# A change to a kernel

A Trainium2 kernel in raw Bass. Each change is traced through the code before it is run; then its result is given, and at the end why.

## The inputs

From the reference program:

~~~python
kernel_name = 'mk_gnn_preln_d4_gnn_r64_d0ae34'
~~~

The reference program's inputs, by name, type and shape:

~~~text
x: float32 [50000, 64]
src: int32 [25000]
dst: int32 [25000]
edge_attr_32: float32 [25000, 32]
edge_type_32: int32 [25000]
L0_gnn_w_m1: float32 [160, 128]
L0_gnn_b_m1: float32 [128]
L0_gnn_w_m2: float32 [128, 128]
L0_gnn_b_m2: float32 [128]
L0_gnn_w_u1: float32 [192, 128]
L0_gnn_b_u1: float32 [128]
L0_gnn_w_u2: float32 [128, 64]
L0_gnn_b_u2: float32 [64]
L1_gnn_basis: float32 [30, 64, 64]
L1_gnn_coeff: float32 [32, 30]
L1_gnn_self_weight: float32 [64, 64]
L1_gnn_bias: float32 [64]
L3_gnn_W: float32 [64, 64]
L3_gnn_b: float32 [64]
L3_gnn_gamma: float32 [64]
L3_gnn_beta: float32 [64]
~~~

## The kernel

This version passes the check below. Parts that the changes do not touch are left out, as marked.

~~~python
from contextlib import ExitStack
import concourse.bass as bass
from concourse import mybir
from concourse.alu_op_type import AluOpType as ALU
ACT = mybir.ActivationFunctionType
F32 = mybir.dt.float32
BF16 = mybir.dt.bfloat16
I32 = mybir.dt.int32
AX = mybir.AxisListType
P = 128
NODES = 50000
EDGES = 25000
D = 64
# ... lines 14 to 17 left out
TG = 4
GS = TG * P
EG = -(-EDGES // GS)
SLOTS = EG * GS
ET = SLOTS // P
PAD = SLOTS - EDGES
ROWS = ET // 2
FAR = 65536
NP = 125
NPP = NODES // NP
NG = 8
DG = NPP // NG
HALF = NG // 2 * NP
SUM_ROWS = -(-(NODES + GS) // P) * P
CLEAR = SUM_ROWS // P * (D + 1) // 25
TINY = 1e-30
LN_EPS = 1e-5
COUNT_CHUNK = SLOTS // 7
class Group:
# ... lines 37 to 46 left out
    def half(self):
# ... lines 48 to 51 left out
    def within(self, count):
        return not isinstance(self.pair, int) or 0 <= self.off < count
    def from_first(self):
        return not isinstance(self.pair, int) or self.off >= 1
    def from_second(self):
        return not isinstance(self.pair, int) or self.off >= 2
def rounds(eng, groups, skew, step):
    first = (skew + 3) // 2 * 2
    last = groups // 2 * 2
    for r in range(first):
        step(Group(0, r))
    with eng.Fori(first // 2, last // 2) as pair:
        step(Group(pair, 0))
        step(Group(pair, 1))
    for r in range(last, groups + skew):
        step(Group(0, r))
def center_rows(vec, done, n, rows, total, centered):
    vec.tensor_reduce(total, rows, AX.X, ALU.add).then_inc(done, 1)
    vec.wait_ge(done, n + 1)
    vec.scalar_tensor_tensor(out=centered, in0=rows, scalar=float(D),
                             in1=total.unsqueeze(2).to_broadcast(list(centered.shape)),
                             op0=ALU.mult, op1=ALU.subtract).then_inc(done, 1)
def scale_rows(vec, done, centered, inverse, out, relu=True):
    scale = inverse.unsqueeze(2).to_broadcast(list(out.shape))
    if relu:
        vec.scalar_tensor_tensor(out=out, in0=centered, scalar=0.0, in1=scale,
                                 op0=ALU.max, op1=ALU.mult).then_inc(done, 1)
# ... lines 79 to 82 left out
def build(nc, x, src, dst, attr, etype, w_m1, b_m1, w_m2, b_m2, w_u1, b_u1, w_u2, b_u2,
# ... lines 84 to 102 left out
    k.x2_table = nc.dram_tensor("x2_table", [NODES, D], F32)
    k.sum_table = nc.dram_tensor("sum_table", [SUM_ROWS, D + 1], F32)
    with ExitStack() as ctx:
        def sb(name, shape, dt=F32, stack=ctx):
            return stack.enter_context(nc.sbuf_tensor(name, shape, dt))
        def sem(name, stack=ctx):
            return stack.enter_context(nc.semaphore(name))
        def pair_of_sems(name, stack=ctx):
            return [sem(name + "0", stack), sem(name + "1", stack)]
        k.sb, k.sem, k.pair_of_sems = sb, sem, pair_of_sems
        k.bank = [ctx.enter_context(nc.psum_tensor(f"bank{i}", [P, 512], F32)) for i in range(8)]
        k.slots = sb("slots", [P, 2 * ET * D])
        k.x_dst = k.slots[:, 0:ET * D].rearrange("p (t d) -> p t d", d=D)
        k.x_src = k.slots[:, ET * D:2 * ET * D].rearrange("p (t d) -> p t d", d=D)
        k.same = sb("same", [P, SLOTS], BF16)
# ... lines 118 to 124 stand in the diff
        k.ones_row = sb("ones_row", [1, P])
        k.eps_col = sb("eps_col", [P, 1])
# ... lines 127 to 141 left out
        k.gamma_b = sb("gamma_b", [P, D])
        k.beta_b = sb("beta_b", [P, D])
# ... lines 144 to 150 left out
def prepare(nc, k):
    with ExitStack() as ctx:
        def sb(name, shape, dt=F32):
            return k.sb(name, shape, dt, ctx)
        def sem(name):
            return k.sem(name, ctx)
# ... lines 157 to 196 left out
        copied = sem("copied")
# ... lines 198 to 224 left out
        with nc.Block() as block:
            @block.sync
            def _(sp):
# ... lines 228 to 300 left out
            def _(pool):
# ... lines 302 to 322 left out
            def _(pe):
                pe.wait_ge(coeff_in, 32)
                for c in range(8):
                    if c >= 4:
                        pe.wait_ge(rel_copied, c - 3)
                    pe.matmul(k.bank[c % 4][0:RELS, :], coeff[:, :], basis_t[:, c * 512:(c + 1) * 512],
                              start=True, stop=True).then_inc(rel_mm, 1)
                pe.wait_ge(order_v, 5)
                pe.matmul(k.bank[4][0:1, 0:1], falls_sum[:, :], ones_col[0:ROWS, :],
                          start=True, stop=True).then_inc(falls_added, 1)
                pe.wait_ge(consts, 5)
                pe.wait_ge(arrays_v, 10)
                for n, a in enumerate((src_in, gath, scat)):
                    for c in range(2):
                        pe.transpose(k.bank[5 + n][:, c * ROWS:(c + 1) * ROWS], a[:, c, :],
                                     k.ident[0:ROWS, 0:ROWS]).then_inc(turned, 1)
                for c in range(2):
                    pe.transpose(k.bank[5][:, (2 + c) * ROWS:(3 + c) * ROWS], srcf[:, c, :],
                                 k.ident[0:ROWS, 0:ROWS]).then_inc(turned, 1)
            @block.scalar
            def _(act):
                for c in range(8):
                    act.wait_ge(rel_mm, c + 1)
                    act.activation(rel[:, c * 512:(c + 1) * 512], k.bank[c % 4][0:RELS, :], ACT.Copy).then_inc(rel_copied, 1)
            @block.vector
            def _(vec):
# ... lines 349 to 374 left out
                with vec.If(unsorted > 0):
# ... lines 376 to 379 left out
                    with vec.Fori(0, ET) as t:
# ... lines 381 to 401 left out
                        vec.tensor_reduce(rank[:, :], counts[:, :], AX.X, ALU.add).then_inc(rank_v, 1)
# ... lines 403 to 413 left out
                vec.tensor_scalar(gath[:, :, :], cur[:, :, :], float(NODES - 1), None, ALU.min).then_inc(arrays_v, 1)
                vec.tensor_scalar(src_in[:, :, :], srcf[:, :, :], float(NODES - 1), None, ALU.min).then_inc(arrays_v, 1)
                vec.wait_ge(arrays_v, 9)
                vec.scalar_tensor_tensor(out=scat[:, :, :], in0=nxt[:, :, :], scalar=float(FAR), in1=cur[:, :, :],
                                         op0=ALU.mult, op1=ALU.add).then_inc(arrays_v, 1)
                vec.wait_ge(turned, 8)
                for n, a in enumerate((k.src_idx, k.dst_idx, k.last_idx)):
                    vec.tensor_copy(a[:, :], k.bank[5 + n][:, 0:ET]).then_inc(idx_ready, 1)
                vec.tensor_copy(k.src_key[:, :], k.bank[5][:, ET:2 * ET]).then_inc(idx_ready, 1)
                vec.wait_ge(idx_ready, 6)
def stage_index(pool, copied, g, ring, idx):
# ... lines 425 to 433 stand in the diff
    pool.sem_inc(settled, 1)
    for to, table, idx, ring in reads:
        stage_index(pool, copied, g, ring, idx)
    pool.wait_ge(copied, (g.n + 1) * len(reads))
    pool.sem_inc(settled, 1)
# ... lines 439 to 445 stand in the diff
    stage_index(pool, copied, g, ring, idx)
    pool.wait_ge(copied, g.n + 1)
# ... lines 448 to 454 stand in the diff
            return k.sb(name, [shape[0], 2] + shape[1:], dt, ctx)
        def sem(name):
            return k.sem(name, ctx)
        rows = two("rows", [NP, NG, D])
        cen0 = two("cen0", [NP, NG, D])
        res0 = two("res0", [NP, NG, D])
# ... lines 461 to 467 stand in the diff
        inverse = k.sb("inverse", [NP, 2, NG], F32, ctx)
        h0t = k.sb("h0t", [P, HALF], F32, ctx)
        h1t = k.sb("h1t", [P, HALF], F32, ctx)
        ut = k.sb("ut", [H, 2, HALF], F32, ctx)
        src_ring = k.sb("src_ring", [P, 2, TG], I32, ctx)
        dst_ring = k.sb("dst_ring", [P, 2, TG], I32, ctx)
        xs_ring = k.sb("xs_ring", [P, 2, TG, D], F32, ctx)
        xd_ring = k.sb("xd_ring", [P, 2, TG, D], F32, ctx)
        x_in = k.pair_of_sems("x_in", ctx)
        ln0, ln1, added2 = sem("ln0"), sem("ln1"), sem("added2")
# ... lines 478 to 483 left out
        pe_wait = sem("pe_wait")
        x1_out = k.pair_of_sems("x1_out", ctx)
        x2_out = k.pair_of_sems("x2_out", ctx)
        gathered = k.pair_of_sems("gathered", ctx)
        kept = k.pair_of_sems("kept", ctx)
        idx_copied = sem("idx_copied")
        pool_wait = sem("pool_wait")
        def nodes(a, g):
            return a.rearrange("(p j) d -> p j d", p=NP)[:, bass.ds(g.n * NG, NG), :]
        with nc.Block() as block:
            @block.sync
            def _(sp):
                def step(r):
                    g = r
                    if g.within(DG):
                        if g.from_second():
                            sp.wait_ge(ln0, (g - 2).n * 5 + 5)
                        sp.dma_start(rows[:, g.buf], nodes(k.x, g)).then_inc(x_in[g.buf], 16)
                    g = r - 2
                    if g.within(EG):
                        sp.wait_ge(gathered[g.buf], (g.half + 1) * (2 * TG * 16))
                        sp.dma_start(k.x_src[:, bass.ds(g.n * TG, TG), :], xs_ring[:, g.buf]).then_inc(kept[g.buf], 16)
                        sp.dma_start(k.x_dst[:, bass.ds(g.n * TG, TG), :], xd_ring[:, g.buf]).then_inc(kept[g.buf], 16)
                    g = r - 3
                    if g.within(DG):
                        sp.wait_ge(ln1, g.n * 5 + 1)
# ... lines 510 to 522 stand in the diff
                stage_index(pool, idx_copied, Group(0, 0), src_ring, k.src_idx)
                stage_index(pool, idx_copied, Group(0, 0), dst_ring, k.dst_idx)
                def gather(r, j):
                    for ring, index in ((xs_ring, src_ring), (xd_ring, dst_ring)):
                        gather_rows(pool, ring[:, r.buf, j, :], k.x, index[:, r.buf, j:j + 1]).then_inc(gathered[r.buf], 16)
                def step(r):
                    if r.from_second():
                        pool.wait_ge(kept[r.buf], r.half * 32)
                    pool.wait_ge(idx_copied, r.n * 2 + 2)
                    pool.sem_inc(pool_wait, 1)
                    gather(r, 0)
                    gather(r, 1)
                    if (r + 1).within(EG):
                        if r.from_first():
                            pool.wait_ge(gathered[(r + 1).buf], (r + 1).half * (2 * TG * 16))
                            pool.sem_inc(pool_wait, 1)
                        stage_index(pool, idx_copied, r + 1, src_ring, k.src_idx)
                        stage_index(pool, idx_copied, r + 1, dst_ring, k.dst_idx)
                    gather(r, 2)
                    gather(r, 3)
                rounds(pool, EG, 0, step)
            @block.vector
            def _(vec):
                def step(r):
                    g = r
                    if g.within(DG):
                        vec.wait_ge(x_in[g.buf], (g.half + 1) * 16)
                        if g.from_second():
                            vec.wait_ge(t0_done, (g - 2).n + 1)
                        center_rows(vec, ln0, g.n * 5, rows[:, g.buf], sums[:, 0, :], cen0[:, g.buf])
                    g = r - 4
# ... lines 554 to 570 stand in the diff
                        if g.from_second():
                            vec.wait_ge(t1_done, (g - 2).n + 1)
                        center_rows(vec, ln1, g.n * 5 + 1, res1[:, g.buf], sums[:, 1, :], cen1[:, g.buf])
                    live = [m for m in range(2) if (r - 2 * m).within(DG)]
                    if not live:
                        return
                    for m, ln, done in ((0, ln0, sq0_done), (1, ln1, sq1_done)):
                        if m in live:
                            vec.wait_ge(done, (r - 2 * m).n + 1)
                            vec.tensor_reduce(roots[:, m, :], squares[:, m], AX.X, ALU.add).then_inc(ln, 1)
                    vec.wait_ge(rooted, r.n + 1)
                    vec.reciprocal(inverse[:, live[0]:live[-1] + 1, :], roots[:, live[0]:live[-1] + 1, :]).then_inc(inverted, 1)
# ... lines 583 to 587 left out
                    if g.within(DG):
                        scale_rows(vec, ln0, cen0[:, g.buf], inverse[:, 0, :], cen0[:, g.buf])
                        vec.wait_ge(ln0, g.n * 5 + 4)
                        vec.tensor_tensor(res0[:, g.buf], rows[:, g.buf], cen0[:, g.buf], ALU.add).then_inc(ln0, 1)
                rounds(vec, DG, 4, step)
            @block.scalar
            def _(act):
# ... lines 595 to 633 left out
            def _(pe):
# ... lines 635 to 643 left out
                def step(r):
                    g = r - 1
                    if g.within(DG):
# ... lines 647 to 649 left out
                        pe.sem_inc(pe_wait, 1)
                        turn(g, cen0, 0, t0_done)
                    g = r - 3
                    if g.within(DG):
# ... lines 654 to 656 left out
                        pe.sem_inc(pe_wait, 1)
                        turn(g, cen1, 2, t1_done)
                    g = r - 1
                    if g.within(DG):
                        pe.wait_ge(h0t_done, g.n + 1)
                        for c in range(2):
                            if g.from_first():
                                pe.wait_ge(ut_done, g.n * 2 + c - 1)
                            pe.matmul(k.bank[4 + c][:, 0:HALF], k.wu1x[c * D:(c + 1) * D, :], h0t[c * D:(c + 1) * D, :],
                                      start=True, stop=True).then_inc(u1_done, 1)
                    g = r - 3
# ... lines 668 to 674 stand in the diff
                                           start=False, stop=True, skip_group_check=True)
                        mm.then_inc(self_done, 1)
                    g = r - 1
                    if g.within(DG):
                        pe.wait_ge(ut_done, g.n * 2 + 2)
                        if g.from_first():
                            pe.wait_ge(ln1, g.n * 5 - 4)
                        bias_first(6, k.bu2_row[:, :])
                        for j in range(NG):
                            at = j // 2 * NP
# ... lines 685 to 688 left out
def layer0(nc, k):
    with ExitStack() as ctx:
        def sb(name, shape, dt=F32):
            return k.sb(name, shape, dt, ctx)
        def sem(name):
            return k.sem(name, ctx)
# ... lines 695 to 699 left out
        stats = sb("l0_stats", [P, 3 * TG])
# ... lines 701 to 711 left out
        last_ring = sb("l0_last_ring", [P, 2, TG], I32)
        zeros = sb("l0_zeros", [P, CLEAR])
        attr_in = k.pair_of_sems("l0_attr_in", ctx)
        ln0, ln1 = sem("l0_ln0"), sem("l0_ln1")
# ... lines 716 to 723 left out
        pe_wait, pool_wait, idx_copied = sem("l0_pe_wait"), sem("l0_pool_wait"), sem("l0_idx_copied")
        scattered = k.pair_of_sems("l0_scattered", ctx)
        zeroed, cleared = sem("l0_zeroed"), sem("l0_cleared")
        sum_flat = k.sum_table[:, :].rearrange("n d -> (n d)").rearrange("(c p f) -> c p f", p=P, f=CLEAR)
        def x_dst(g):
            return k.x_dst[:, bass.ds(g.n * TG, TG), :]
        def x_src(g):
            return k.x_src[:, bass.ds(g.n * TG, TG), :]
        def spans(r):
            return (0 if r.within(EG) else 2 * TG), (3 * TG if (r - 3).within(EG) else 2 * TG)
        with nc.Block() as block:
            @block.sync
            def _(sp):
                def step(r):
                    if r.from_second():
                        sp.wait_ge(turned, (r - 2).n + 1)
                    sp.dma_start(attr[:, r.buf], k.attr_s[bass.ds(r.n * GS, GS), :].rearrange("(t p) c -> p t c", p=P)
                                 ).then_inc(attr_in[r.buf], 16)
                sp.wait_ge(zeroed, 1)
                for c in range(sum_flat.shape[0]):
                    sp.dma_start(sum_flat[c], zeros[:, :]).then_inc(cleared, 16)
                rounds(sp, EG, 0, step)
                sp.wait_ge(cleared, sum_flat.shape[0] * 16)
            @block.gpsimd
            def _(pool):
                def step(g):
                    scatter_group(pool, g, x1, ln1, g.n * 5 + 1, k.x1_table, k.last_idx, last_ring,
                                  idx_copied, scattered, pool_wait)
                rounds(pool, EG, 0, step)
                for b in range(2):
                    pool.wait_ge(scattered[b], (EG + 1 - b) // 2 * TG * 16)
            @block.vector
            def _(vec):
# ... lines 757 to 821 left out
            def _(act):
# ... lines 823 to 873 left out
            def _(pe):
# ... lines 875 to 940 left out
def layer1(nc, k):
    with ExitStack() as ctx:
        def sb(name, shape, dt=F32):
            return k.sb(name, shape, dt, ctx)
        def sem(name):
            return k.sem(name, ctx)
# ... lines 947 to 954 left out
        stats = sb("l1_stats", [P, TG])
# ... lines 956 to 963 left out
        x2 = sb("l1_x2", [P, 2, TG, D])
        src_ring = sb("l1_src_ring", [P, 2, TG], I32)
        last_ring = sb("l1_last_ring", [P, 2, TG], I32)
        wrel_in, types_in = sem("l1_wrel_in"), k.pair_of_sems("l1_types_in", ctx)
        gathered, scattered = k.pair_of_sems("l1_gathered", ctx), k.pair_of_sems("l1_scattered", ctx)
# ... lines 969 to 972 left out
        pe_wait, pool_wait = sem("l1_pe_wait"), sem("l1_pool_wait")
        src_copied, last_copied = sem("l1_src_copied"), sem("l1_last_copied")
        with nc.Block() as block:
            @block.sync
            def _(sp):
                sp.dma_start(wrel[:, :, :], k.rel_rows[:, :].rearrange("(k r) (i o) -> (r i) k o", r=2, o=D)).then_inc(wrel_in, 16)
                def step(r):
                    if r.from_second():
                        sp.wait_ge(z_made, (r - 1).n * PAIRS)
                    sp.dma_start(types[:, r.buf, :], k.type_row[bass.ds(r.n * GS, GS)].partition_broadcast(P)
                                 ).then_inc(types_in[r.buf], 16)
                rounds(sp, EG, 0, step)
            @block.gpsimd
            def _(pool):
                def step(r):
                    g = r
                    if g.within(EG):
                        if g.from_second():
                            pool.wait_ge(ln, (g - 2).n * 5 + 2)
                        gather_group(pool, g, ((xs[:, g.buf], k.x1_table, k.src_idx, src_ring),),
                                     src_copied, gathered, pool_wait)
                    g = r - 4
                    if g.within(EG):
                        scatter_group(pool, g, x2, updated, g.n * 5 + 5, k.x2_table, k.last_idx, last_ring,
                                      last_copied, scattered, pool_wait)
                rounds(pool, EG, 4, step)
                for b in range(2):
                    pool.wait_ge(scattered[b], (EG + 1 - b) // 2 * TG * 16)
            @block.vector
            def _(vec):
# ... lines 1003 to 1065 left out
            def _(act):
# ... lines 1067 to 1087 left out
            def _(pe):
# ... lines 1089 to 1124 left out
def layer2(nc, k):
    with ExitStack() as ctx:
        def sb(name, shape, dt=F32):
            return k.sb(name, shape, dt, ctx)
        def sem(name):
            return k.sem(name, ctx)
        SIDES = 2 * TG
        xx = sb("l2_xx", [P, 2, TG, 2, D])
# ... lines 1133 to 1135 left out
        stats = sb("l2_stats", [P, SIDES])
# ... lines 1137 to 1149 left out
        before = sb("l2_before", [P, TG])
        away = sb("l2_away", [P, TG])
        drop_i = sb("l2_drop_i", [P, TG], I32)
        drop = sb("l2_drop", [P, TG])
        sums = sb("l2_sums", [P, 2, TG, D + 1])
        src_ring = sb("l2_src_ring", [P, 2, TG], I32)
        dst_ring = sb("l2_dst_ring", [P, 2, TG], I32)
        add_ring = sb("l2_add_ring", [P, 2, TG], I32)
        gathered, kept, key_in = (k.pair_of_sems("l2_" + n, ctx) for n in ("gathered", "kept", "key_in"))
        ln, dots, packed = sem("l2_ln"), sem("l2_dots"), sem("l2_packed")
        sq_done, h_sq_done = sem("l2_sq_done"), sem("l2_h_sq_done")
        rooted, normed, inverted, exped = sem("l2_rooted"), sem("l2_normed"), sem("l2_inverted"), sem("l2_exped")
# ... lines 1162 to 1168 stand in the diff
            @block.sync
            def _(sp):
                def step(r):
                    g = r
                    if g.within(EG):
                        if g.from_second():
                            sp.wait_ge(packed, (g - 1).n * PACK)
                        sp.dma_start(key_row[:, g.buf, :], k.src_row[bass.ds(g.n * GS, GS)].partition_broadcast(P)
                                     ).then_inc(key_in[g.buf], 16)
                    g = r - 1
# ... lines 1179 to 1188 stand in the diff
                pool.iota(drop_i[:, :], pattern=[[P, TG]], base=NODES, channel_multiplier=1).then_inc(consts, 1)
                pool.wait_ge(consts, 2)
                pool.affine_select(out=earlier[:, :, :], in_=earlier[:, :, :], compare_op=ALU.is_gt, fill=0.0,
                                   base=0, pattern=[[P, TG], [-1, GS]], channel_multiplier=1).then_inc(consts, 1)
                def step(r):
                    g = r
# ... lines 1195 to 1201 stand in the diff
                    g = r - 3
                    if g.within(EG):
                        pool.wait_ge(sums_out, g.n + 1)
                        pool.wait_ge(indexed, g.n + 1)
                        if g.from_first():
                            pool.wait_ge(added, g.n * (TG * 16))
                        pool.sem_inc(pool_wait, 1)
                        for t in range(TG):
                            pool.indirect_dma_start(
                                k.sum_table[:, :], bass.IndirectOffsetOnAxis(ap=add_ring[:, g.buf, t:t + 1], axis=0),
                                sums[:, g.buf, t, :], None, compute_op=ALU.add).then_inc(added, 16)
# ... lines 1213 to 1215 left out
            def _(vec):
                vec.wait_ge(consts, 3)
                vec.tensor_copy(drop[:, :], drop_i[:, :]).then_inc(consts, 1)
                def step(r):
                    g = r - 2
                    if g.within(EG):
# ... lines 1222 to 1224 left out
                        vec.tensor_tensor(v[:, :, 0:D], h[:, g.buf, :, 1, :], e[:, g.buf, :].unsqueeze(2).to_broadcast([P, TG, D]),
                                          ALU.mult).then_inc(packed, 1)
                        vec.tensor_copy(v[:, :, D], e[:, g.buf, :]).then_inc(packed, 1)
                        vec.wait_ge(key_in[g.buf], (g.half + 1) * 16)
                        key = k.src_key[:, bass.ds(g.n * TG, TG)]
                        vec.tensor_copy(away[:, :], key).then_inc(packed, 1)
                        vec.wait_ge(packed, g.n * PACK + 3)
                        for t in range(TG):
                            vec.tensor_scalar(equal[:, t, :], key_row[:, g.buf, :], away[:, t:t + 1], None,
                                              ALU.is_equal).then_inc(packed, 1)
                        for t in range(TG):
                            vec.wait_ge(packed, g.n * PACK + 4 + t)
                            vec.scalar_tensor_tensor(out=junk[:, t, :], in0=equal[:, t, :], scalar=1.0, in1=earlier[:, t, :],
                                                     op0=ALU.mult, op1=ALU.mult, accum_out=before[:, t:t + 1]).then_inc(packed, 1)
# ... lines 1239 to 1250 stand in the diff
                    g = r
                    if g.within(EG):
                        vec.wait_ge(gathered[g.buf], (g.half + 1) * (2 * TG * 16))
                        center_rows(vec, ln, g.n * 4, sides(xx, g), stats[:, :], sides(h, g))
                    g = r - 1
                    if g.within(EG):
                        vec.tensor_tensor(prod[:, :, :], h[:, g.buf, :, 0, :], h[:, g.buf, :, 1, :], ALU.mult).then_inc(dots, 1)
                        vec.wait_ge(dots, g.n * 7 + 1)
                        vec.tensor_reduce(dot[:, :], prod[:, :, :], AX.X, ALU.add).then_inc(dots, 1)
                    g = r
                    if g.within(EG):
                        vec.wait_ge(sq_done, g.n + 1)
                        vec.tensor_reduce(roots[:, :], squares[:, :, :], AX.X, ALU.add).then_inc(ln, 1)
                    g = r - 1
                    if g.within(EG):
                        vec.wait_ge(h_sq_done, g.n + 1)
                        vec.tensor_reduce(norms[:, :, :].rearrange("p t s -> p (t s)"), h_squares[:, :, :], AX.X, ALU.add).then_inc(dots, 1)
# ... lines 1268 to 1287 left out
            def _(act):
                def step(r):
# ... lines 1290 to 1312 left out
                    if g.within(EG):
                        act.wait_ge(dots, g.n * 7 + 7)
                        if g.from_second():
                            act.wait_ge(packed, (g - 1).n * PACK)
# ... lines 1317 to 1319 left out
            def _(pe):
                def step(g):
                    pe.wait_ge(packed, g.n * PACK + 3 + TG)
                    if g.from_first():
                        pe.wait_ge(sums_out, g.n)
                    pe.sem_inc(pe_wait, 1)
                    for t in range(TG):
                        for u in range(TG):
                            mm = pe.matmul(k.bank[0][:, t * (D + 1):(t + 1) * (D + 1)], equal[:, u, t * P:(t + 1) * P],
                                           v[:, u, :], start=u == 0, stop=u == TG - 1)
                    mm.then_inc(summed, 1)
                rounds(pe, EG, 0, step)
def layer3(nc, k):
    with ExitStack() as ctx:
        def sb(name, shape, dt=F32):
# ... lines 1335 to 1345 stand in the diff
        roots = sb("l3_roots", [P, 2, TG])
        inverse = sb("l3_inverse", [P, 2, TG])
        ht = sb("l3_ht", [D, GS])
        msg = sb("l3_msg", [D, 2, GS])
        agg = sb("l3_agg", [D, 2, GS])
        deg = sb("l3_deg", [P, TG])
# ... lines 1352 to 1417 stand in the diff
                        if g.from_second():
                            vec.wait_ge(rows_done, (g - 2).n + 1)
                        if g.from_first():
                            vec.wait_ge(scanned, g.n)
                        vec.tensor_tensor_scan(agg[:, g.buf, :], k.same[0:D, bass.ds(g.n * GS, GS)], msg[:, g.buf, :],
                                               agg[:, (g - 1).buf, GS - 1:GS] if g.from_first() else 0.0,
# ... lines 1424 to 1430 stand in the diff
                        vec.reciprocal(deg[:, :], deg[:, :]).then_inc(lnb, 1)
                        vec.wait_ge(lnb, n + 2)
                        vec.wait_ge(rows_done, g.n + 1)
                        vec.scalar_tensor_tensor(out=mean[:, :, :], in0=sums, scalar=0.0,
                                                 in1=deg[:, :].unsqueeze(2).to_broadcast([P, TG, D]),
                                                 op0=ALU.max, op1=ALU.mult).then_inc(lnb, 1)
                        vec.wait_ge(lnb, n + 3)
                        center_rows(vec, lnb, n + 3, mean[:, :, :], stats[:, 1, :], y[:, :, :])
# ... lines 1439 to 1441 left out
                    for m, g, ln, done in ((0, r, lna, sqa_done), (1, r - 3, lnb, sqb_done)):
                        if g.within(EG):
                            vec.wait_ge(done, g.n + 1)
                            vec.tensor_reduce(roots[:, m, :], squares[:, m], AX.X, ALU.add).then_inc(ln, 1)
                    vec.wait_ge(rooted, r.n + 1)
                    vec.reciprocal(inverse[:, lo:hi, :], roots[:, lo:hi, :]).then_inc(inverted, 1)
                    vec.wait_ge(inverted, r.n + 1)
                    g = r
                    if g.within(EG):
# ... lines 1451 to 1484 stand in the diff
                        act.wait_ge(turned, g.n + 1)
                        if g.from_first():
# ... lines 1487 to 1489 left out
                        if g.from_second():
                            act.wait_ge(scanned, (g - 2).n + 1)
                        act.activation(msg[:, g.buf, :], k.bank[1][0:D, :], ACT.Identity, bias=k.b3c[:, 0:1]).then_inc(msg_done, 1)
                rounds(act, EG, 3, step)
            @block.tensor
            def _(pe):
# ... lines 1496 to 1502 stand in the diff
                        for t in range(TG):
                            mm = pe.transpose(k.bank[0][0:D, t * P:(t + 1) * P], h[:, g.buf, t, :], k.ident[:, :])
                        mm.then_inc(turned, 1)
                    g = r - 2
# ... lines 1507 to 1513 stand in the diff
                        mm.then_inc(rows_done, 1)
                    g = r
                    if g.within(EG):
                        pe.wait_ge(ht_done, g.n + 1)
                        if g.from_first():
                            pe.wait_ge(msg_done, g.n)
                        pe.sem_inc(pe_wait, 1)
                        pe.matmul(k.bank[1][0:D, :], k.w3[:, :], ht[:, :], start=True, stop=True).then_inc(m_done, 1)
                rounds(pe, EG, 2, step)
def write_last(nc, k):
    with ExitStack() as ctx:
        rows = k.sb("out_rows", [P, 2, TG, D], F32, ctx)
        last_ring = k.sb("out_last_ring", [P, 2, TG], I32, ctx)
        copied, idx_copied, pool_wait, act_wait = (
            k.sem("out_" + n, ctx) for n in ("copied", "idx_copied", "pool_wait", "act_wait"))
        scattered = k.pair_of_sems("out_scattered", ctx)
        with nc.Block() as block:
            @block.scalar
            def _(act):
                def step(g):
                    if g.from_second():
                        act.wait_ge(scattered[g.buf], g.half * (TG * 16))
                        act.sem_inc(act_wait, 1)
                    act.activation(rows[:, g.buf], k.x_dst[:, bass.ds(g.n * TG, TG), :], ACT.Copy).then_inc(copied, 1)
                rounds(act, EG, 0, step)
# ... lines 1539 to 1545 stand in the diff
_INS = ["x", "src", "dst", "edge_attr_32", "edge_type_32", "L0_gnn_w_m1", "L0_gnn_b_m1", "L0_gnn_w_m2",
        "L0_gnn_b_m2", "L0_gnn_w_u1", "L0_gnn_b_u1", "L0_gnn_w_u2", "L0_gnn_b_u2", "L1_gnn_basis",
# ... lines 1548 to 1566 left out
~~~

## The check

Each version is built for the chip and then run in the instruction-level simulator with its race detector on. The run must end, and the outputs must be finite and agree with the reference within bounds. A version can fail by a data race, a semaphore race, a deadlock, NaN or inf, wrong values, a read of memory that it has not written, or a refusal by the build. The simulator fills memory that was never written with NaN and refuses most reads of bytes that still belong to an earlier tile.

## Change 1, to the kernel above

~~~diff
--- before.py
+++ after.py
@@ -118,7 +118,6 @@
         k.src_idx = sb("src_idx", [P, ET], I32)
         k.dst_idx = sb("dst_idx", [P, ET], I32)
         k.last_idx = sb("last_idx", [P, ET], I32)
-        k.first_idx = sb("first_idx", [P, ET], I32)
         k.src_key = sb("src_key", [P, ET])
         k.degree = sb("degree", [P, ET])
         k.ident = sb("ident", [P, P])
@@ -425,9 +424,9 @@
     pool.tensor_copy(ring[:, g.buf, :], idx[:, bass.ds(g.n * TG, TG)]).then_inc(copied, 1)
 def gather_rows(pool, to, table, index):
     return pool.indirect_dma_start(to, None, table[:, :], bass.IndirectOffsetOnAxis(ap=index, axis=0))
-def scatter_rows(pool, table, frm, index):
+def scatter_rows(pool, table, frm, index, **how):
     return pool.indirect_dma_start(table[:, :], bass.IndirectOffsetOnAxis(ap=index, axis=0), frm, None,
-                                   bounds_check=NODES - 1, oob_is_err=False)
+                                   bounds_check=NODES - 1, oob_is_err=False, **how)
 def gather_group(pool, g, reads, copied, gathered, settled):
     if g.from_second():
         pool.wait_ge(gathered[g.buf], g.half * (len(reads) * TG * 16))
@@ -439,7 +438,7 @@
     for t in range(TG):
         for to, table, idx, ring in reads:
             gather_rows(pool, to[:, t], table, ring[:, g.buf, t:t + 1]).then_inc(gathered[g.buf], 16)
-def scatter_group(pool, g, rows, ready, count, table, idx, ring, copied, scattered, settled):
+def scatter_group(pool, g, rows, ready, count, table, idx, ring, copied, scattered, settled, **how):
     if g.from_second():
         pool.wait_ge(scattered[g.buf], g.half * (TG * 16))
     pool.sem_inc(settled, 1)
@@ -448,7 +447,7 @@
     pool.wait_ge(ready, count)
     pool.sem_inc(settled, 1)
     for t in range(TG):
-        scatter_rows(pool, table, rows[:, g.buf, t, :], ring[:, g.buf, t:t + 1]).then_inc(scattered[g.buf], 16)
+        scatter_rows(pool, table, rows[:, g.buf, t, :], ring[:, g.buf, t:t + 1], **how).then_inc(scattered[g.buf], 16)
 def dense(nc, k):
     with ExitStack() as ctx:
         def two(name, shape, dt=F32):
@@ -461,7 +460,6 @@
         cen1 = two("cen1", [NP, NG, D])
         res1 = two("res1", [NP, NG, D])
         res2 = two("res2", [NP, NG, D])
-        outs = two("outs", [NP, NG, D])
         squares = k.sb("squares", [NP, 2, NG, D], F32, ctx)
         sums = k.sb("sums", [NP, 2, NG], F32, ctx)
         roots = k.sb("roots", [NP, 2, NG], F32, ctx)
@@ -510,13 +508,12 @@
                         sp.dma_start(nodes(k.x1_table, g), res1[:, g.buf]).then_inc(x1_out[g.buf], 16)
                     g = r - 5
                     if g.within(DG):
-                        sp.wait_ge(added2, g.n * 2 + 2)
+                        sp.wait_ge(added2, g.n + 1)
                         sp.dma_start(nodes(k.x2_table, g), res2[:, g.buf]).then_inc(x2_out[g.buf], 16)
-                        sp.dma_start(nodes(k.out, g), outs[:, g.buf]).then_inc(x2_out[g.buf], 16)
                 rounds(sp, DG, 5, step)
                 for b in range(2):
                     sp.wait_ge(x1_out[b], (DG + 1 - b) // 2 * 16)
-                    sp.wait_ge(x2_out[b], (DG + 1 - b) // 2 * 32)
+                    sp.wait_ge(x2_out[b], (DG + 1 - b) // 2 * 16)
                     sp.wait_ge(kept[b], (EG + 1 - b) // 2 * 32)
             @block.gpsimd
             def _(pool):
@@ -554,17 +551,15 @@
                     if g.within(DG):
                         vec.wait_ge(self_done, g.n + 1)
                         if g.from_second():
-                            vec.wait_ge(x2_out[g.buf], g.half * 32)
+                            vec.wait_ge(x2_out[g.buf], g.half * 16)
                         vec.tensor_tensor(res2[:, g.buf], res1[:, g.buf],
                                           k.bank[7][0:NP, :].rearrange("p (j d) -> p j d", d=D), ALU.add).then_inc(added2, 1)
-                        vec.wait_ge(added2, g.n * 2 + 1)
-                        vec.tensor_tensor(outs[:, g.buf], res2[:, g.buf],
-                                          k.beta_b[0:NP, :].unsqueeze(1).to_broadcast([NP, NG, D]), ALU.add).then_inc(added2, 1)
                     g = r - 2
                     if g.within(DG):
                         vec.wait_ge(u2_done, g.n + 1)
                         if g.from_second():
                             vec.wait_ge(x1_out[g.buf], g.half * 16)
+                            vec.wait_ge(added2, (g - 2).n + 1)
                         vec.tensor_tensor(res1[:, g.buf], res0[:, g.buf],
                                           k.bank[6][0:NP, :].rearrange("p (j d) -> p j d", d=D), ALU.add).then_inc(ln1, 1)
                         vec.wait_ge(ln1, g.n * 5 + 1)
@@ -668,7 +663,7 @@
                     if g.within(DG):
                         pe.wait_ge(h1t_done, g.n + 1)
                         if g.from_first():
-                            pe.wait_ge(added2, g.n * 2 - 1)
+                            pe.wait_ge(added2, g.n)
                         bias_first(7, k.brel_row[:, :])
                         for j in range(NG // 2):
                             mm = pe.matmul(k.bank[7][0:NP, j * P:(j + 1) * P], h1t[:, j * NP:(j + 1) * NP], k.wself[:, :],
@@ -1162,7 +1157,7 @@
         summed, sums_out, added = sem("l2_summed"), sem("l2_sums_out"), sem("l2_added")
         consts, indexed = sem("l2_consts"), sem("l2_indexed")
         pe_wait, pool_wait, idx_copied = sem("l2_pe_wait"), sem("l2_pool_wait"), sem("l2_idx_copied")
-        PACK = 7 + 2 * TG
+        PACK = 6 + 2 * TG
         def sides(a, g):
             return a[:, g.buf].rearrange("p t s d -> p (t s) d")
         with nc.Block() as block:
@@ -1179,10 +1174,9 @@
                     if g.within(EG):
                         sp.wait_ge(gathered[g.buf], (g.half + 1) * (2 * TG * 16))
                         sp.dma_start(k.x_src[:, bass.ds(g.n * TG, TG), :], xx[:, g.buf, :, 0, :]).then_inc(kept[g.buf], 16)
-                        sp.dma_start(k.x_dst[:, bass.ds(g.n * TG, TG), :], xx[:, g.buf, :, 1, :]).then_inc(kept[g.buf], 16)
                 rounds(sp, EG, 1, step)
                 for b in range(2):
-                    sp.wait_ge(kept[b], (EG + 1 - b) // 2 * 32)
+                    sp.wait_ge(kept[b], (EG + 1 - b) // 2 * 16)
             @block.gpsimd
             def _(pool):
                 pool.memset(earlier[:, :, :], 1.0).then_inc(consts, 1)
@@ -1195,7 +1189,7 @@
                     if g.within(EG):
                         if g.from_second():
                             pool.wait_ge(ln, (g - 2).n * 4 + 2)
-                            pool.wait_ge(kept[g.buf], g.half * 32)
+                            pool.wait_ge(kept[g.buf], g.half * 16)
                         gather_group(pool, g, ((xx[:, g.buf, :, 0, :], k.x2_table, k.src_idx, src_ring),
                                                (xx[:, g.buf, :, 1, :], k.x2_table, k.dst_idx, dst_ring)),
                                      idx_copied, gathered, pool_wait)
@@ -1239,12 +1233,10 @@
                         vec.wait_ge(packed, g.n * PACK + 3 + 2 * TG)
                         vec.tensor_scalar(before[:, :], before[:, :], 0.5, None, ALU.is_gt).then_inc(packed, 1)
                         vec.wait_ge(packed, g.n * PACK + 4 + 2 * TG)
-                        vec.scalar_tensor_tensor(out=k.first_idx[:, bass.ds(g.n * TG, TG)], in0=before[:, :], scalar=float(FAR),
-                                                 in1=away[:, :], op0=ALU.mult, op1=ALU.add).then_inc(packed, 1)
                         vec.tensor_tensor(away[:, :], drop[:, :], away[:, :], ALU.subtract).then_inc(packed, 1)
+                        vec.wait_ge(packed, g.n * PACK + 5 + 2 * TG)
+                        vec.tensor_tensor(away[:, :], away[:, :], before[:, :], ALU.mult).then_inc(packed, 1)
                         vec.wait_ge(packed, g.n * PACK + 6 + 2 * TG)
-                        vec.tensor_tensor(away[:, :], away[:, :], before[:, :], ALU.mult).then_inc(packed, 1)
-                        vec.wait_ge(packed, g.n * PACK + 7 + 2 * TG)
                         if g.from_second():
                             vec.wait_ge(added, (g - 1).n * (TG * 16))
                         vec.tensor_tensor(add_ring[:, g.buf, :], away[:, :], key, ALU.add).then_inc(indexed, 1)
@@ -1335,11 +1327,14 @@
             return k.sb(name, shape, dt, ctx)
         def sem(name):
             return k.sem(name, ctx)
-        ss = sb("l3_ss", [P, 2, TG, 2, D + 1])
-        total = sb("l3_total", [P, TG, 2])
-        change = sb("l3_change", [P, TG, 2, D])
+        ss = sb("l3_ss", [P, 2, TG, D + 1])
+        total = sb("l3_total", [P, TG])
+        change = sb("l3_change", [P, TG, D])
         x3 = sb("l3_x3", [P, TG, D])
-        outs = sb("l3_outs", [P, 2, TG, D])
+        x2 = sb("l3_x2", [NP, 2, NG, D])
+        node_sums = sb("l3_node_sums", [NP, 2, NG, D + 1])
+        node_total = sb("l3_node_total", [NP, NG])
+        outs = sb("l3_outs", [NP, 2, NG, D])
         h = sb("l3_h", [P, 2, TG, D])
         squares = sb("l3_squares", [P, 2, TG, D])
         stats = sb("l3_stats", [P, 2, TG])
@@ -1352,66 +1347,84 @@
         mean = sb("l3_mean", [P, TG, D])
         y = sb("l3_y", [P, TG, D])
         src_ring = sb("l3_src_ring", [P, 2, TG], I32)
-        dst_ring = sb("l3_dst_ring", [P, 2, TG], I32)
-        first_ring = sb("l3_first_ring", [P, 2, TG], I32)
-        gathered, scattered = k.pair_of_sems("l3_gathered", ctx), k.pair_of_sems("l3_scattered", ctx)
+        gathered = k.pair_of_sems("l3_gathered", ctx)
+        nodes_in, out_stored, outed = k.pair_of_sems("l3_nodes_in", ctx), k.pair_of_sems("l3_out_stored", ctx), sem("l3_outed")
         lna, lnb = sem("l3_lna"), sem("l3_lnb")
         sqa_done, sqb_done, rooted, inverted = sem("l3_sqa_done"), sem("l3_sqb_done"), sem("l3_rooted"), sem("l3_inverted")
         turned, ht_done, m_done, msg_done = sem("l3_turned"), sem("l3_ht_done"), sem("l3_m"), sem("l3_msg_done")
         scanned, rows_done = sem("l3_scanned"), sem("l3_rows")
-        pe_wait, pool_wait, idx_copied, first_copied = (sem("l3_" + n) for n in ("pe_wait", "pool_wait", "idx_copied", "first_copied"))
+        pe_wait, pool_wait, idx_copied = (sem("l3_" + n) for n in ("pe_wait", "pool_wait", "idx_copied"))
         def x_dst(g):
             return k.x_dst[:, bass.ds(g.n * TG, TG), :]
         def x_src(g):
             return k.x_src[:, bass.ds(g.n * TG, TG), :]
         def live(r):
             return (0 if r.within(EG) else 1), (2 if (r - 3).within(EG) else 1)
+        def nodes(a, g):
+            return a[0:NODES, :].rearrange("(p j) d -> p j d", p=NP)[:, bass.ds(g.n * NG, NG), :]
         with nc.Block() as block:
+            @block.sync
+            def _(sp):
+                def step(r):
+                    g = r
+                    if g.within(DG):
+                        if g.from_second():
+                            sp.wait_ge(outed, (g - 2).n * 5 + 5)
+                        sp.dma_start(x2[:, g.buf], nodes(k.x2_table, g)).then_inc(nodes_in[g.buf], 16)
+                        sp.dma_start(node_sums[:, g.buf], nodes(k.sum_table, g)).then_inc(nodes_in[g.buf], 16)
+                    g = r - 1
+                    if g.within(DG):
+                        sp.wait_ge(outed, g.n * 5 + 5)
+                        sp.dma_start(nodes(k.out, g), outs[:, g.buf]).then_inc(out_stored[g.buf], 16)
+                rounds(sp, DG, 1, step)
+                for b in range(2):
+                    sp.wait_ge(out_stored[b], (DG + 1 - b) // 2 * 16)
             @block.gpsimd
             def _(pool):
                 def step(r):
                     g = r
                     if g.within(EG):
                         if g.from_second():
-                            pool.wait_ge(lna, (g - 2).n * 10 + 3)
-                        gather_group(pool, g, ((ss[:, g.buf, :, 0, :], k.sum_table, k.src_idx, src_ring),
-                                               (ss[:, g.buf, :, 1, :], k.sum_table, k.dst_idx, dst_ring)),
+                            pool.wait_ge(lna, (g - 2).n * 8 + 3)
+                        gather_group(pool, g, ((ss[:, g.buf], k.sum_table, k.src_idx, src_ring),),
                                      idx_copied, gathered, pool_wait)
-                    g = r - 1
-                    if g.within(EG):
-                        if g.from_first():
-                            pool.wait_ge(scattered[(g - 1).buf], ((g - 1).half + 1) * (TG * 16))
-                        scatter_group(pool, g, outs, lna, g.n * 10 + 6, k.out, k.first_idx, first_ring,
-                                      first_copied, scattered, pool_wait)
-                rounds(pool, EG, 1, step)
-                for b in range(2):
-                    pool.wait_ge(scattered[b], (EG + 1 - b) // 2 * TG * 16)
+                rounds(pool, EG, 0, step)
             @block.vector
             def _(vec):
                 def step(r):
                     g = r
                     if g.within(EG):
-                        n = g.n * 10
-                        vec.wait_ge(gathered[g.buf], (g.half + 1) * (2 * TG * 16))
-                        vec.tensor_scalar(total[:, :, :], ss[:, g.buf, :, :, D], TINY, None, ALU.max).then_inc(lna, 1)
+                        n = g.n * 8
+                        vec.wait_ge(gathered[g.buf], (g.half + 1) * (TG * 16))
+                        vec.tensor_scalar(total[:, :], ss[:, g.buf, :, D], TINY, None, ALU.max).then_inc(lna, 1)
                         vec.wait_ge(lna, n + 1)
-                        vec.reciprocal(total[:, :, :], total[:, :, :]).then_inc(lna, 1)
+                        vec.reciprocal(total[:, :], total[:, :]).then_inc(lna, 1)
                         vec.wait_ge(lna, n + 2)
-                        vec.tensor_tensor(change[:, :, :, :].rearrange("p t s d -> p (t s) d"),
-                                          ss[:, g.buf, :, :, 0:D].rearrange("p t s d -> p (t s) d"),
-                                          total[:, :, :].rearrange("p t s -> p (t s)").unsqueeze(2).to_broadcast([P, 2 * TG, D]),
-                                          ALU.mult).then_inc(lna, 1)
+                        vec.tensor_tensor(change[:, :, :], ss[:, g.buf, :, 0:D],
+                                          total[:, :].unsqueeze(2).to_broadcast([P, TG, D]), ALU.mult).then_inc(lna, 1)
                         vec.wait_ge(lna, n + 3)
-                        vec.tensor_tensor(x3[:, :, :], change[:, :, 0, :], x_src(g), ALU.add).then_inc(lna, 1)
-                        vec.tensor_tensor(x_dst(g), change[:, :, 1, :], x_dst(g), ALU.add).then_inc(lna, 1)
+                        vec.tensor_tensor(x3[:, :, :], change[:, :, :], x_src(g), ALU.add).then_inc(lna, 1)
                         vec.wait_ge(lna, n + 4)
                         if g.from_second():
-                            vec.wait_ge(scattered[g.buf], g.half * (TG * 16))
-                        vec.tensor_tensor(outs[:, g.buf], x3[:, :, :], k.beta_b[:, :].unsqueeze(1).to_broadcast([P, TG, D]),
-                                          ALU.add).then_inc(lna, 1)
-                        if g.from_second():
                             vec.wait_ge(turned, (g - 2).n + 1)
-                        center_rows(vec, lna, n + 6, x3[:, :, :], stats[:, 0, :], h[:, g.buf])
+                        center_rows(vec, lna, n + 4, x3[:, :, :], stats[:, 0, :], h[:, g.buf])
+                    g = r
+                    if g.within(DG):
+                        n = g.n * 5
+                        vec.wait_ge(nodes_in[g.buf], (g.half + 1) * 32)
+                        vec.tensor_scalar(node_total[:, :], node_sums[:, g.buf, :, D], TINY, None, ALU.max).then_inc(outed, 1)
+                        vec.wait_ge(outed, n + 1)
+                        vec.reciprocal(node_total[:, :], node_total[:, :]).then_inc(outed, 1)
+                        vec.wait_ge(outed, n + 2)
+                        if g.from_second():
+                            vec.wait_ge(out_stored[g.buf], g.half * 16)
+                        vec.tensor_tensor(outs[:, g.buf], node_sums[:, g.buf, :, 0:D],
+                                          node_total[:, :].unsqueeze(2).to_broadcast([NP, NG, D]), ALU.mult).then_inc(outed, 1)
+                        vec.wait_ge(outed, n + 3)
+                        vec.tensor_tensor(outs[:, g.buf], outs[:, g.buf], x2[:, g.buf], ALU.add).then_inc(outed, 1)
+                        vec.wait_ge(outed, n + 4)
+                        vec.tensor_tensor(outs[:, g.buf], outs[:, g.buf],
+                                          k.beta_b[0:NP, :].unsqueeze(1).to_broadcast([NP, NG, D]), ALU.add).then_inc(outed, 1)
                     g = r - 2
                     if g.within(EG):
                         vec.wait_ge(msg_done, g.n + 1)
@@ -1424,7 +1437,7 @@
                                                ALU.mult, ALU.add).then_inc(scanned, 1)
                     g = r - 3
                     if g.within(EG):
-                        n = g.n * 10
+                        n = g.n * 8
                         sums = k.bank[2][:, 0:TG * D].rearrange("p (t d) -> p t d", d=D)
                         vec.tensor_scalar(deg[:, :], k.degree[:, bass.ds(g.n * TG, TG)], 1e-6, None, ALU.add).then_inc(lnb, 1)
                         vec.wait_ge(lnb, n + 1)
@@ -1451,34 +1464,29 @@
                         scale_rows(vec, lna, h[:, g.buf], inverse[:, 0, :], h[:, g.buf])
                     g = r - 3
                     if g.within(EG):
-                        n = g.n * 10
+                        n = g.n * 8
                         scale_rows(vec, lnb, y[:, :, :], inverse[:, 1, :], y[:, :, :], relu=False)
                         vec.wait_ge(lnb, n + 7)
-                        vec.tensor_tensor(y[:, :, :], y[:, :, :], k.gamma_b[:, :].unsqueeze(1).to_broadcast([P, TG, D]),
+                        vec.tensor_tensor(x_dst(g), y[:, :, :], k.gamma_b[:, :].unsqueeze(1).to_broadcast([P, TG, D]),
                                           ALU.mult).then_inc(lnb, 1)
-                        vec.wait_ge(lnb, n + 8)
-                        vec.tensor_tensor(y[:, :, :], y[:, :, :], k.beta_b[:, :].unsqueeze(1).to_broadcast([P, TG, D]),
-                                          ALU.add).then_inc(lnb, 1)
-                        vec.wait_ge(lnb, n + 9)
-                        vec.tensor_tensor(x_dst(g), x_dst(g), y[:, :, :], ALU.add).then_inc(lnb, 1)
                 rounds(vec, EG, 3, step)
             @block.scalar
             def _(act):
                 def step(r):
                     g = r
                     if g.within(EG):
-                        act.wait_ge(lna, g.n * 10 + 8)
+                        act.wait_ge(lna, g.n * 8 + 6)
                         act.activation(squares[:, 0], h[:, g.buf], ACT.Square, scale=0.125).then_inc(sqa_done, 1)
                     g = r - 3
                     if g.within(EG):
-                        act.wait_ge(lnb, g.n * 10 + 5)
+                        act.wait_ge(lnb, g.n * 8 + 5)
                         act.activation(squares[:, 1], y[:, :, :], ACT.Square, scale=0.125).then_inc(sqb_done, 1)
                     lo, hi = live(r)
                     if lo < hi:
                         if r.within(EG):
-                            act.wait_ge(lna, r.n * 10 + 9)
+                            act.wait_ge(lna, r.n * 8 + 7)
                         if (r - 3).within(EG):
-                            act.wait_ge(lnb, (r - 3).n * 10 + 6)
+                            act.wait_ge(lnb, (r - 3).n * 8 + 6)
                         act.activation(roots[:, lo:hi, :], roots[:, lo:hi, :], ACT.Sqrt, bias=k.eps_col[:, 0:1]).then_inc(rooted, 1)
                     g = r
                     if g.within(EG):
@@ -1496,7 +1504,7 @@
                 def step(r):
                     g = r
                     if g.within(EG):
-                        pe.wait_ge(lna, g.n * 10 + 10)
+                        pe.wait_ge(lna, g.n * 8 + 8)
                         if g.from_first():
                             pe.wait_ge(ht_done, g.n)
                         pe.sem_inc(pe_wait, 1)
@@ -1507,7 +1515,7 @@
                     if g.within(EG):
                         pe.wait_ge(scanned, g.n + 1)
                         if g.from_first():
-                            pe.wait_ge(lnb, g.n * 10 - 7)
+                            pe.wait_ge(lnb, g.n * 8 - 5)
                         pe.sem_inc(pe_wait, 1)
                         for t in range(TG):
                             mm = pe.transpose(k.bank[2][:, t * D:(t + 1) * D], agg[:, g.buf, t * P:(t + 1) * P], k.ident[0:D, 0:D])
@@ -1539,7 +1547,8 @@
             @block.gpsimd
             def _(pool):
                 def step(g):
-                    scatter_group(pool, g, rows, copied, g.n + 1, k.out, k.last_idx, last_ring, idx_copied, scattered, pool_wait)
+                    scatter_group(pool, g, rows, copied, g.n + 1, k.out, k.last_idx, last_ring, idx_copied, scattered, pool_wait,
+                                  compute_op=ALU.add)
                 rounds(pool, EG, 0, step)
                 for b in range(2):
                     pool.wait_ge(scattered[b], (EG + 1 - b) // 2 * TG * 16)
~~~

### Trace

1. Inventory in diff order.
- `first_idx` is dropped.
- `scatter_rows` and `scatter_group` take `**how`.
- dense: `outs` is dropped, `added2` goes from two counts to one per group, `x2_out` goes from 32 to 16, and a wait on `added2` is added before the `res1` write.
- dense pe: the bank 7 wait is renumbered.
- layer2: `PACK` is 6+2*TG, the `x_dst` store is removed, `kept` goes from 32 to 16, and the `first_idx` op is removed.
- layer3: `ss`, `total` and `change` lose a side. `x2`, `node_sums`, `node_total` and a new `outs` appear, with sems `nodes_in`, `out_stored` and `outed`. A sync program is added, the scatter goes, `lna`/`lnb` go from 10 to 8 per group, and `x_dst(g)` receives `y*gamma`.
- write_last: `compute_op=ALU.add`.

2. Constants: EG = 49, SLOTS = 25088, NPP = 400, DG = 50, TG = 4, SUM_ROWS = 50560.

3. dense `added2`. Only `res2` increments it now. The store of group g waits `g.n + 1`, which is exact. pe at group g waits `g.n`, so group g-1 has read bank 7. At g=1 it waits 1, and at g=49 it waits 49. Nothing printed still expects two counts.

4. dense `res1` reuse. Does the new wait `added2 >= (g-2).n + 1` stall vector on itself? In step r, `res2` of r-4 is issued before `res1` of r-2. For r=4, g=2: the wait is 1, and group 0 has just been issued. For r=51, g=49: the wait is 48, and group 47 (the 48th) is issued. It can always be met, and it covers the read of `res1[buf]` that the removed `added2` wait used to cover.

5. dense `x2_out`. There is one 16 per group. The write of `res2` for g waits `g.half * 16`: g=2 waits 16, which is group 0. The end waits 25*16 on both sems. The next store on one sem follows that wait through vector, so two in-flight DMAs never mix their partial counts.

6. layer2 `packed`. Count the increments: v 1, copy 2, away 3, four `equal` 7, four `junk` 11, `before` 12, subtract 13, multiply 14. `PACK` = 14. The subtract follows the wait for 12, the multiply waits `5 + 2*TG` = 13, and the ring add waits 14. pe waits 3+TG = 7, meaning v and `equal` are complete. For g=1 the base is 14. The sp and act waits are multiples of `PACK` and follow along.

7. layer2 `kept`. One store of 16 per group. The gather of g waits `g.half * 16`, and the end waits 25*16 and 24*16. The dst half of `xx` has lost its DMA reader. Its printed vector readers are covered by `ln >= (g-2)*4 + 2`, which includes both the reduce and the centering. `kept` for g+2 cannot be issued before its gather, which waited for g.

8. layer3 `lna`. max 1, reciprocal 2, change 3, x3 4, reduce 5, centered 6, roots 7, scale 8. act's squares wait 6, its sqrt waits 7, and pe waits 8. `center_rows(vec, lna, n + 4, ...)` waits n+5 inside, after its reduce. The pool may refill `ss[buf]` at (g-2)*8+3, after both reads. `gathered` rises by 4*16 = 64 per group, and both `gather_group` with `len(reads)` 1 and vector's `(half+1)*(TG*16)` agree.

9. layer3 `lnb`. deg 1, reciprocal 2, mean 3, reduce 4, centered 5, roots 6, scale 7, gamma 8. act waits 5 and 6. pe waits `g.n*8 - 5`, which for g=1 is 3, the mean that read bank 2. The next group's wait for `n + 1` includes the previous count 8, so `y` is not rewritten while the gamma multiply reads it.

10. Do 50 node groups fit rounds made for 49? `rounds(vec, EG, 3, step)` runs 0..5, pairs up to 47, then `range(48, 52)`. Static r=48 and 49 pass `within(50)`; 50 and 51 do not. Groups 0..49 each run once. At r=49 `live` gives (1, 2), so the remaining half of the step goes on with `r-3` = 46. sp runs 0, 1, pairs 2..49, then r=50, where only the store of 49 runs. The counts meet.

11. `outed` and the DMA sems. Five increments per group, with a wait before each dependent op. The load of g waits `(g-2).n*5 + 5`, after `x2` and `node_sums` of that buffer were read. The two loads put 32 on `nodes_in[buf]`, and vector waits `(half+1)*32`: g=0 gives 32, g=2 gives 64, g=48 gives 800. Vector's write of `outs[buf]` waits `half*16`, the store of g-2. `node_total` is overwritten after its last reader, since the wait for n+3 passed.

12. Can sp and vector lock? sp's step r-1 ends with the store of r-2, which needs vector's group r-2. Vector's group r-2 needs the load of r-2, two steps back, and the store of r-4, issued at sp step r-3. For r=2: store 0 happens at step 1 after `outed >= 5`, and vector group 0 needs only load 0. Each wait points backwards. pe and act feed the other parts of the vector step from earlier groups, with no dependence on sp.

13. Operands and space. The node ops are `[125, 8, 64]` from partition 0, with broadcasts `[NP, NG, D]` from `node_total` and `beta_b[0:NP]`. All are SBUF fp32. The growth in layer3 is about 7 KB, leaving that phase near 33 KB, below dense's roughly 40 KB over the same persistent tensors, so space closes. The DRAM view `a[0:NODES, :]` divides as 125*400.

14. Who wrote the sources? `sum_table` is cleared in full in layer0: each of the 25 chunks holds 128*CLEAR elements. layer2 then adds into it. A node with no out-edge reads 0, max with 1e-30 gives a reciprocal of 1e30, and 0*1e30 = 0, so no NaN. `x2_table` is written for all nodes in dense and for the last rows in layer1, which waits on `scattered`. The end of layer2's `added` wait is in left-out lines; the old gather relied on the same completion.

15. Values. Old result for a dst node: x2 + change + y*gamma + beta. New: the node pass stores x2 + change + beta, and write_last adds y*gamma. The two match. Nodes without in-edges keep x3 + beta, and nodes with no edges keep x2 + beta. Slots that are not the last of their dst carry an index raised by FAR and are dropped.

16. The accumulate. The Trainium skill's page on DMA bandwidth and descriptors says duplicates within one indirect add lose addends, and that an accumulate beside another access of the same bytes loses writes. `scat` is `nxt*FAR + cur`, so with sorted destinations one in-range slot per node remains over all 196 columns. Concurrent scatters therefore touch disjoint rows. layer2's four unsequenced adds per group are likewise disjoint by row. The initial `out` stores are fenced by `sp.wait_ge(out_stored[b], 25*16)` before the layer3 block ends. The add is issued from gpsimd, which that page requires for accumulate, and both sides are fp32. Bounds check together with add is a pairing not printed before; the Trainium skill does not say anything against it.

17. Does anything still need the old `x_dst` contents in layer3? `x3` uses `x_src` only, and `x_dst(g)` is now write-only there. write_last copies it, then scatters after `copied`.

18. Weighing. Every renumbered count closes, and the new node stream covers all 50 groups. The riskiest new access is the read-modify-write of `k.out` in write_last. It is closed by the `out_stored` drain and by the unique `last_idx` rows. The remaining doubt is the bounds-checked add and how overlapping adds are judged. The forecast is that it passes.

Verdict before the run: it passes the check (chance of passing: 85 in 100).

### Result

The version passed the check.

## Why change 1 passed

A near version failed with a data race:

~~~text
RaceCondition: Single-core race (core 0)
WRITE(res1) without proper synchronization with prior op READ(res1) which is DVE instruction #67, but this WRITE is only synchronized with DVE instructions through #65.
Prior Instruction I-890 : DVE TensorTensor wait:S[self_done]>=1 out=[dt.float32@res2_set:[[1024, 125], [1, 512]]] in=[dt.float32@res1_set:[[1024, 125], [1, 512]], dt.float32@bank7_set:[[512, 125], [1, 512]]] op=AluOpType.add  update:S[added2]++1
Current Instruction I-893 : DVE TensorTensor wait:S[x1_out0]>=16 out=[dt.float32@res1_set:[[1024, 125], [1, 512]]] in=[dt.float32@res0_set:[[1024, 125], [1, 512]], dt.float32@bank6_set:[[512, 125], [1, 512]]] op=AluOpType.add  update:S[ln1]++1
~~~

From that version to this one:

~~~diff
--- before.py
+++ after.py
@@ -560,4 +560,5 @@
                         if g.from_second():
                             vec.wait_ge(x1_out[g.buf], g.half * 16)
+                            vec.wait_ge(added2, (g - 2).n + 1)
                         vec.tensor_tensor(res1[:, g.buf], res0[:, g.buf],
                                           k.bank[6][0:NP, :].rearrange("p (j d) -> p j d", d=D), ALU.add).then_inc(ln1, 1)
~~~

The easiest place to break was `res1` in dense. In one vector step the add of group r-4 reads `res1[:, g.buf]` into `res2`, and the add of group r-2 then writes the same buffer. The old kernel issued the `outs` add between them behind `vec.wait_ge(added2, g.n * 2 + 1)`, so the read had completed before the write. The change removes that wait along with `outs`. The remaining `x1_out` wait covers only the DMA store's read of `res1`.

The near version stops exactly there. I-890 waits `self_done>=1` and reads `res1`. I-893 waits `x1_out0>=16` and writes it, synchronized only through DVE #65 while the read is #67. Here `vec.wait_ge(added2, (g - 2).n + 1)` asks for 1 at group 2, which I-890's `added2` increment supplies. At group 49 it asks for 48, supplied by group 47, issued earlier in the same step.

The deciding fact comes from the message: the overwrite of `res1` had no completion wait on the earlier read on the same engine. It is not shown for every such pair: the kernel before the change reads `away` for `first_idx` and overwrites it in the next subtract with no wait between, and that kernel passed. The skill page on VectorE measures only same-engine read-after-write as unsafe, so harm to a chip from this write-after-read is not run.

The new `k.out` accumulate is fenced by the `out_stored` waits that end layer3's sync program.

The trace in hindsight. The forecast was right. Step 4 decided it: it named the `res1` read that the removed `added2` wait used to cover, and checked that 1 and 48 can be met.

Step 10 is false at "sp runs 0, 1, pairs 2..49": with skew 1, `first` is 4, so steps 0..3 are static and the pairs cover 4..49. Each step still runs once. Step 12 is false where it says that pe and act feed the vector step from earlier groups: in step r vector also waits for act's squares and roots of group r itself (`sqa_done`, `rooted`). They follow from vector's own centering and reduce earlier in the step, so its conclusion stands.

Steps 14 and 16 rested on left-out lines: the end of layer2's `added` wait, and how `nxt` and the sorted slots are made. The pass settles, for the simulator only, the bounds-checked add and the accumulates into `k.out`.

To carry over. When a removed instruction takes its wait with it, check whether that wait also held back a later write on the same engine to a buffer an earlier instruction reads; a wait on the buffer's DMA store need not cover the engine's own read.
